# Gated cross-attention, then six layers of windowed self-attention and gated feed-forward

A Trainium2 kernel in Tile, and a series of changes to it. Each change is traced through the code, then its result is given.

The first phase loops over eight sequences: it normalises `x`, forms q, k and v on TensorE, runs a 16-head softmax over the context, and leaves the gated sum in `x1[b]` and a normalised, transposed, half-shifted copy in `st[b]`. The second phase runs six layers over `st[b]`: `project` computes rotary, normalised q and k, `attend` computes masked attention in two tiles of 128 tokens, and `feed_forward` treats two sequences at a time. VectorE and ScalarE empty PSUM, GpSimd takes SBUF-only products, and the next layer's weights load into the other `wpool` slot. A last loop transposes `st[b]` back, applies the tanh gate, adds `x1[b]` and stores `res`. The order between engines comes from the recorded reads and writes of each tile and from the slot counts of each tag.

## The inputs

The reference program's inputs, by name, type and shape:

~~~text
x: float32 [8, 256, 128]
ctx_1024: float32 [8, 256, 128]
g_xattn: float32 [1]
g_ffn: float32 [1]
L0_xattn_Wq: float32 [128, 128]
L0_xattn_bq: float32 [128]
L0_xattn_Wk: float32 [128, 128]
L0_xattn_bk: float32 [128]
L0_xattn_Wv: float32 [128, 128]
L0_xattn_bv: float32 [128]
L0_xattn_Wo: float32 [128, 128]
L0_xattn_bo: float32 [128]
L0_ffn_Wqkv: float32 [6, 128, 3072]
L0_ffn_q_scale: float32 [6, 64]
L0_ffn_k_scale: float32 [6, 64]
L0_ffn_Wo: float32 [6, 1024, 128]
L0_ffn_ln_g: float32 [6, 128]
L0_ffn_ln_b: float32 [6, 128]
L0_ffn_W1: float32 [6, 128, 682]
L0_ffn_b1: float32 [6, 682]
L0_ffn_W2: float32 [6, 341, 128]
L0_ffn_b2: float32 [6, 128]
~~~

## The kernel

This version passes the check below.

~~~python
from contextlib import ExitStack
import numpy as np
import concourse.bass as bass
import concourse.tile as tile
from concourse import mybir
from concourse.masks import make_identity
from concourse._compat import with_exitstack
F32 = mybir.dt.float32
BF16 = mybir.dt.bfloat16
I32 = mybir.dt.int32
AF = mybir.ActivationFunctionType
ALU = mybir.AluOpType
AX = mybir.AxisListType
PSUM = bass.MemoryType.PSUM
P = 128
B, T, D = 8, 256, 128
NT = T // P
XH, XD = 16, 8
DEPTH, HEADS, DH, WIN = 6, 16, 64, 32
INNER = HEADS * DH
NPAIR = HEADS // 2
FF = int(D * 4 * 2 / 3)
FCH = [(0, 128), (128, 128), (256, FF - 256)]
EPS = 1e-5
MASKED = -1e30
@with_exitstack
def tile_gated_block(ctx: ExitStack, tc: tile.TileContext, a: dict, out: bass.AP):
    nc = tc.nc
    const = ctx.enter_context(tc.tile_pool(name="const", bufs=1))
    state = ctx.enter_context(tc.tile_pool(name="state", bufs=1))
    wpool = ctx.enter_context(tc.tile_pool(name="weights", bufs=2))
    small = ctx.enter_context(tc.tile_pool(name="small", bufs=4))
    ident = const.tile([P, P], F32, name="ident")
    make_identity(nc, ident)
    ident_b = const.tile([P, P], BF16, name="ident_b")
    nc.vector.tensor_copy(ident_b, ident)
    half_neg = const.tile([P, 2 * HEADS], F32, name="half_neg")
    nc.gpsimd.memset(half_neg, -0.5)
    gate = {}
    for n in ("g_xattn", "g_ffn"):
        raw = const.tile([P, 1], F32, name=f"raw_{n}")
        nc.gpsimd.dma_start(raw, a[n].partition_broadcast(P))
        gate[n] = const.tile([P, 1], F32, name=f"tanh_{n}")
        nc.scalar.activation(gate[n], raw, AF.Tanh)
    def load_const(name, shape, src, dtype=F32):
        t = const.tile(shape, dtype, name=name)
        nc.gpsimd.dma_start(t, src)
        return t
    rope = {
        n: load_const(n, [P, NT, DH], a[n].rearrange("(t p) d -> p t d", p=P))
        for n in ("c_cos_q", "c_sin_q", "c_cos_k", "c_sin_k")
    }
    mask = load_const("mask", [P, WIN + P], a["c_mask"], BF16)
    mask_own = const.tile([P, 4, P], BF16, name="mask_own")
    mask_ext = const.tile([P, 3, WIN + P], BF16, name="mask_ext")
    for i in range(4):
        nc.vector.tensor_copy(mask_own[:, i, :], mask[:, WIN:])
    for i in range(3):
        nc.vector.tensor_copy(mask_ext[:, i, :], mask)
    qk_scale = {
        n: load_const(n, [P, DEPTH, DH], a[f"L0_ffn_{n}"].partition_broadcast(P))
        for n in ("q_scale", "k_scale")
    }
    with nc.allow_non_contiguous_dma(reason="small vectors onto partitions"):
        ln_g = load_const("ln_g", [P, DEPTH], a["L0_ffn_ln_g"].rearrange("l p -> p l"))
        ln_b = load_const("ln_b", [P, DEPTH], a["L0_ffn_ln_b"].rearrange("l p -> p l"))
        b2 = load_const("b2", [P, DEPTH], a["L0_ffn_b2"].rearrange("l p -> p l"))
        b1 = const.tile([P, 2, 3, DEPTH], F32, name="b1")
        for s in range(2):
            for c, (o, n) in enumerate(FCH):
                nc.gpsimd.dma_start(
                    b1[:n, s, c, :],
                    a["L0_ffn_b1"][:, s * FF + o : s * FF + o + n].rearrange("l p -> p l"),
                )
    x1 = [state.tile([P, NT, D], F32, name=f"x1_{b}") for b in range(B)]
    st = [state.tile([P, T + 1], F32, name=f"st_{b}") for b in range(B)]
    for b in range(B):
        nc.gpsimd.memset(st[b][64:, 0:1], 0.0)
    def inverse_sqrt(x, least):
        x = x.rearrange("p i h -> p (i h)")
        y = small.tile([P, 2 * HEADS], F32, tag="rn", name="rn")
        t = small.tile([P, 2 * HEADS], F32, tag="rn_t", name="rn_t")
        nc.vector.tensor_scalar(x, x, least, None, ALU.max)
        yi = y.bitcast(I32)
        nc.vector.tensor_scalar(yi, x.bitcast(I32), 1, None, ALU.logical_shift_right)
        nc.vector.tensor_scalar(yi, yi, -1.0, float(0x5F3759DF), ALU.mult, ALU.add)
        for _ in range(3):
            nc.vector.tensor_tensor(t, x, y, ALU.mult)
            nc.vector.scalar_tensor_tensor(t, t, -0.5, y, ALU.mult, ALU.mult)
            nc.vector.scalar_tensor_tensor(y, t, 1.5, y, ALU.add, ALU.mult)
        return y.rearrange("p (i h) -> p i h", i=2)
    def layer_norm(dst, srcs, tag):
        n = len(srcs)
        mv = small.tile([P, n, 2], F32, tag=f"mv{tag}", name="mv")
        for i, s in enumerate(srcs):
            stats = small.tile([P, 6], F32, tag="stats", name="stats")
            nc.vector.bn_stats(stats, s)
            nc.vector.bn_aggr(mv[:, i, :], stats)
        rstd = small.tile([P, n], F32, tag=f"rstd{tag}", name="rstd")
        nc.vector.tensor_scalar(rstd, mv[:, :, 1], EPS, None, ALU.add)
        nc.gpsimd.tensor_tensor(rstd, rstd, half_neg[:, :n], ALU.pow)
        for i, s in enumerate(srcs):
            nc.vector.tensor_scalar(
                dst[:, i, :], s, mv[:, i, 0:1], rstd[:, i : i + 1], ALU.subtract, ALU.mult
            )
    def load_layer(l):
        w = {}
        w["qkv"] = wpool.tile([P, 3 * INNER], F32, tag="qkv", name="w_qkv")
        for i in range(3):
            nc.sync.dma_start(
                w["qkv"][:, i * INNER : (i + 1) * INNER],
                a["L0_ffn_Wqkv"][l][:, i * INNER : (i + 1) * INNER],
            )
        w["o"] = wpool.tile([P, NPAIR, D], F32, tag="o", name="w_o")
        nc.sync.dma_start(w["o"], a["L0_ffn_Wo"][l].rearrange("(c p) d -> p c d", p=P))
        w["1"] = wpool.tile([P, 2 * FF], F32, tag="w1", name="w_1")
        nc.sync.dma_start(w["1"], a["L0_ffn_W1"][l])
        w["2"] = wpool.tile([P, 3, D], F32, tag="w2", name="w_2")
        for c, (o, n) in enumerate(FCH):
            nc.sync.dma_start(w["2"][:n, c, :], a["L0_ffn_W2"][l][o : o + n, :])
        for s in ("q", "k"):
            sc = qk_scale[f"{s}_scale"][:, l : l + 1, :]
            for n in ("cos", "sin"):
                w[n + s] = wpool.tile([P, NT, DH], F32, tag=n + s, name=n + s)
            nc.gpsimd.tensor_tensor(
                w["cos" + s], rope[f"c_cos_{s}"], sc.to_broadcast([P, NT, DH]), ALU.mult
            )
            for lo, hi in ((0, 32), (32, 0)):
                nc.gpsimd.tensor_tensor(
                    w["sin" + s][:, :, lo : lo + 32],
                    rope[f"c_sin_{s}"][:, :, lo : lo + 32],
                    sc[:, :, hi : hi + 32].to_broadcast([P, NT, 32]),
                    ALU.mult,
                )
        return w
    with ExitStack() as c1:
        xc = c1.enter_context(tc.tile_pool(name="x_const", bufs=1))
        io = c1.enter_context(tc.tile_pool(name="x_io", bufs=2))
        wk = c1.enter_context(tc.tile_pool(name="x_work", bufs=2))
        pp = c1.enter_context(tc.tile_pool(name="x_probs", bufs=4))
        ps_s = c1.enter_context(tc.tile_pool(name="x_ps_s", bufs=3, space=PSUM))
        ps_t = c1.enter_context(tc.tile_pool(name="x_ps_t", bufs=2, space=PSUM))
        ps_o = c1.enter_context(tc.tile_pool(name="x_ps_o", bufs=1, space=PSUM))
        ps_m = c1.enter_context(tc.tile_pool(name="x_ps_m", bufs=2, space=PSUM))
        w_nat = {}
        for n in ("Wq", "Wk", "Wv", "Wo"):
            w_nat[n] = xc.tile([P, D], F32, name=f"nat_{n}")
            nc.sync.dma_start(w_nat[n], a[f"L0_xattn_{n}"])
        bias_pad = {}
        for n in ("bq", "bk"):
            bias_pad[n] = xc.tile([P, 4], F32, name=f"pad_{n}")
            nc.vector.memset(bias_pad[n], 0.0)
            src = a[f"L0_xattn_{n}"].rearrange("(g j i) -> j i g", j=4, i=XD)
            for j in range(4):
                nc.gpsimd.dma_start(bias_pad[n][32 * j : 32 * j + XD, :], src[j])
        bias_row = {}
        for n in ("bv", "bo"):
            bias_row[n] = xc.tile([P, D], F32, name=f"row_{n}")
            nc.gpsimd.dma_start(bias_row[n], a[f"L0_xattn_{n}"].partition_broadcast(P))
        w_t = {}
        for n in ("Wq", "Wk", "Wv", "Wo"):
            pt = ps_m.tile([P, D], F32, tag="m", name="pw")
            nc.tensor.transpose(pt, w_nat[n], ident)
            if n in ("Wq", "Wk"):
                w_t[n] = xc.tile([P, 4, 4, 32], F32, name=f"t_{n}")
                nc.vector.memset(w_t[n], 0.0)
                nc.vector.tensor_copy(
                    w_t[n][:, :, :, 0:XD], pt.rearrange("p (g j i) -> p g j i", g=4, j=4)
                )
            else:
                w_t[n] = xc.tile([P, D], F32, name=f"t_{n}")
                nc.vector.tensor_copy(w_t[n], pt)
        for b in range(B):
            xin = io.tile([P, NT, D], F32, tag="xin", name="xin")
            cin = io.tile([P, NT, D], F32, tag="cin", name="cin")
            nc.sync.dma_start(xin, a["x"][b].rearrange("(t p) d -> p t d", p=P))
            nc.sync.dma_start(cin, a["ctx_1024"][b].rearrange("(t p) d -> p t d", p=P))
            if b == 0:
                w = load_layer(0)
            y = wk.tile([P, NT, D], F32, tag="y", name="y")
            layer_norm(y, [xin[:, t, :] for t in range(NT)], "x")
            act_t = {}
            for n, src in (("y", y), ("c", cin)):
                pt = ps_m.tile([P, T], F32, tag="m", name="pt")
                for t in range(NT):
                    nc.tensor.transpose(pt[:, t * P : (t + 1) * P], src[:, t, :], ident)
                act_t[n] = wk.tile([P, T], F32, tag=f"{n}T", name=f"{n}T")
                nc.scalar.copy(act_t[n], pt)
            qT = wk.tile([P, 4, T], F32, tag="qT", name="qT")
            kT = wk.tile([P, 4, T], F32, tag="kT", name="kT")
            for g2 in range(2):
                for dst, wn, src, bias in (
                    (qT, "Wq", "y", "bq"),
                    (kT, "Wk", "c", "bk"),
                ):
                    pm = ps_m.tile([P, 2, T], F32, tag="m", name="pm")
                    for i in range(2):
                        g = 2 * g2 + i
                        nc.tensor.matmul(
                            pm[:, i, :],
                            w_t[wn][:, g].rearrange("p j i -> p (j i)"),
                            act_t[src],
                            start=True,
                            stop=True,
                        )
                    for i in range(2):
                        g = 2 * g2 + i
                        if dst is qT:
                            nc.vector.tensor_scalar(
                                qT[:, g, :], pm[:, i, :], bias_pad[bias][:, g : g + 1],
                                XD ** -0.5, ALU.add, ALU.mult,
                            )
                        else:
                            nc.vector.tensor_scalar(
                                kT[:, g, :], pm[:, i, :], bias_pad[bias][:, g : g + 1],
                                None, ALU.add,
                            )
            v = wk.tile([P, NT, D], F32, tag="v", name="v")
            pm = ps_m.tile([P, NT, D], F32, tag="m", name="pv")
            for t in range(NT):
                nc.tensor.matmul(
                    pm[:, t, :], act_t["c"][:, t * P : (t + 1) * P], w_t["Wv"],
                    start=True, stop=True,
                )
            nc.vector.tensor_tensor(
                v, pm, bias_row["bv"].unsqueeze(1).to_broadcast([P, NT, D]), ALU.add
            )
            y2 = wk.tile([P, NT, D], F32, tag="y2", name="y2")
            for t in range(NT):
                nmax = small.tile([P, 4, 4], F32, tag="x_nmax", name="nmax")
                sums = small.tile([P, 4, 4], F32, tag="x_sums", name="sums")
                po = ps_o.tile([P, XH, XD], F32, tag="o", name="po")
                def scores(g0, j):
                    pss = ps_s.tile([P, 2, T], F32, tag="s", name="pss")
                    for i in range(2):
                        nc.tensor.matmul(
                            pss[:, i, :],
                            qT[32 * j : 32 * j + XD, g0 + i, t * P : (t + 1) * P],
                            kT[32 * j : 32 * j + XD, g0 + i, :],
                            start=True,
                            stop=True,
                        )
                    nc.vector.tensor_reduce(
                        nmax[:, g0 : g0 + 2, j], pss, AX.X, ALU.max, negate=True
                    )
                    pr = pp.tile([P, 2, T], F32, tag="pr", name="pr")
                    for i in range(2):
                        nc.scalar.activation(
                            pr[:, i, :], pss[:, i, :], AF.Exp,
                            bias=nmax[:, g0 + i, j : j + 1],
                            accum_out=sums[:, g0 + i, j : j + 1],
                        )
                    return pr
                def values(g0, j, pr, on_act):
                    ptr = ps_t.tile([P, 2, NT, P], F32, tag="t", name="ptr")
                    for i in range(2):
                        for kt in range(NT):
                            nc.tensor.transpose(
                                ptr[:, i, kt, :], pr[:, i, kt * P : (kt + 1) * P], ident
                            )
                    prT = pp.tile([P, 2, NT, P], F32, tag="prT", name="prT")
                    if on_act:
                        nc.scalar.copy(prT, ptr)
                    else:
                        nc.vector.tensor_copy(prT, ptr)
                    for i in range(2):
                        h = 4 * (g0 + i) + j
                        for kt in range(NT):
                            nc.tensor.matmul(
                                po[:, h, :], prT[:, i, kt, :],
                                v[:, kt, h * XD : (h + 1) * XD],
                                start=(kt == 0), stop=(kt == NT - 1),
                            )
                order = [(g0, j) for g0 in (0, 2) for j in range(4)]
                pend = []
                for n, (g0, j) in enumerate(order):
                    pend.append((g0, j, scores(g0, j), n % 4 == 0))
                    if len(pend) > 2:
                        values(*pend.pop(0))
                for p in pend:
                    values(*p)
                rs = small.tile([P, XH], F32, tag="x_rs", name="rs")
                nc.vector.reciprocal(rs, sums.rearrange("p g j -> p (g j)"))
                o = wk.tile([P, XH, XD], F32, tag="o", name="o")
                nc.vector.tensor_tensor(
                    o, po, rs.unsqueeze(2).to_broadcast([P, XH, XD]), ALU.mult
                )
                pt = ps_m.tile([P, P], F32, tag="m", name="pot")
                nc.tensor.transpose(pt, o.rearrange("p h d -> p (h d)"), ident)
                oT = wk.tile([P, P], F32, tag="oT", name="oT")
                nc.scalar.copy(oT, pt)
                pm = ps_m.tile([P, D], F32, tag="m", name="pout")
                nc.tensor.matmul(pm, oT, w_t["Wo"], start=True, stop=True)
                att = wk.tile([P, D], F32, tag="att", name="att")
                nc.vector.tensor_tensor(att, pm, bias_row["bo"], ALU.add)
                nc.vector.scalar_tensor_tensor(
                    x1[b][:, t, :], att, gate["g_xattn"], xin[:, t, :], ALU.mult, ALU.add
                )
            layer_norm(y2, [x1[b][:, t, :] for t in range(NT)], "x")
            pt = ps_m.tile([P, T], F32, tag="m", name="pst")
            for t in range(NT):
                nc.tensor.transpose(pt[:, t * P : (t + 1) * P], y2[:, t, :], ident)
            nc.vector.tensor_copy(st[b][0:64, 0:T], pt[0:64, :])
            nc.vector.tensor_copy(st[b][64:128, 1 : T + 1], pt[64:128, :])
    wk = ctx.enter_context(tc.tile_pool(name="work", bufs=2))
    tmp = ctx.enter_context(tc.tile_pool(name="tmp", bufs=2))
    pp = ctx.enter_context(tc.tile_pool(name="probs", bufs=4))
    ps_big = ctx.enter_context(tc.tile_pool(name="ps_big", bufs=2, space=PSUM))
    ps_s = ctx.enter_context(tc.tile_pool(name="ps_s", bufs=2, space=PSUM))
    ps_m = ctx.enter_context(tc.tile_pool(name="ps_m", bufs=2, space=PSUM))
    def add_to_stream(b, pm, bias=None):
        for lo, c in ((0, 0), (64, 1)):
            s = st[b][lo : lo + 64, c : c + T]
            if bias is None:
                nc.vector.tensor_tensor(s, pm[lo : lo + 64, :], s, ALU.add)
            else:
                nc.vector.scalar_tensor_tensor(
                    s, pm[lo : lo + 64, :], bias[lo : lo + 64, :], s, ALU.add, ALU.add
                )
    def project(b, t, w, qT, kT, v):
        xs = st[b][:, t * P : (t + 1) * P]
        ss = small.tile([P, 2, HEADS], F32, tag="ss", name="ss")
        rot = []
        for i, s in enumerate(("q", "k")):
            pj = ps_big.tile([P, HEADS, DH], F32, tag="big", name="pj")
            for c in range(2):
                o = i * INNER + c * 512
                nc.tensor.matmul(
                    pj[:, c * 8 : (c + 1) * 8, :], xs, w["qkv"][:, o : o + 512],
                    start=True, stop=True,
                )
            sq = tmp.tile([P, HEADS, DH], F32, tag="sq", name="sq")
            nc.scalar.activation(sq, pj, AF.Square)
            u = tmp.tile([P, HEADS, DH], F32, tag="u", name="u", bufs=3)
            r = tmp.tile([P, HEADS, DH], F32, tag="r", name="r")
            nc.vector.tensor_tensor(
                u, pj, w["cos" + s][:, t : t + 1, :].to_broadcast([P, HEADS, DH]), ALU.mult
            )
            for lo, hi in ((0, 32), (32, 0)):
                nc.vector.tensor_tensor(
                    r[:, :, lo : lo + 32], pj[:, :, hi : hi + 32],
                    w["sin" + s][:, t : t + 1, lo : lo + 32].to_broadcast([P, HEADS, 32]),
                    ALU.mult,
                )
            nc.vector.tensor_reduce(ss[:, i, :], sq, AX.X, ALU.add)
            nc.gpsimd.tensor_tensor(u, u, r, ALU.add)
            rot.append(u)
        pj = ps_big.tile([P, INNER], F32, tag="big", name="pj")
        for c in range(2):
            o = 2 * INNER + c * 512
            nc.tensor.matmul(
                pj[:, c * 512 : (c + 1) * 512], xs, w["qkv"][:, o : o + 512],
                start=True, stop=True,
            )
        nc.scalar.copy(v[:, t, :], pj)
        rn = inverse_sqrt(ss, 1e-24)
        for i, (eng, dst) in enumerate(((nc.vector, qT), (nc.vector, kT))):
            u = rot[i]
            eng.tensor_tensor(
                u, u, rn[:, i, :].unsqueeze(2).to_broadcast([P, HEADS, DH]), ALU.mult
            )
            uf = u.rearrange("p h d -> p (h d)")
            for c4 in range(2):
                pt = ps_m.tile([P, 4, P], F32, tag="m", name="pqt")
                for c in range(4):
                    cc = c4 * 4 + c
                    nc.tensor.transpose(pt[:, c, :], uf[:, cc * P : (cc + 1) * P], ident)
                nc.scalar.copy(dst[:, c4 * 4 : c4 * 4 + 4, t * P : (t + 1) * P], pt)
    GROUPS = (
        [[0, 2, 4, 6], [1, 3, 5, 7], [8, 10, 12, 14], [9, 11, 13, 15]],
        [[0, 2, 4], [1, 3, 5], [6, 8, 10], [7, 9, 11], [12, 14], [13, 15]],
    )
    def attend(b, t, qT, kT, v, vc, oT):
        nk = P if t == 0 else P + WIN
        k0 = 0 if t == 0 else P - WIN
        msk = mask_own if t == 0 else mask_ext
        nmax = small.tile([P, HEADS], F32, tag="nmax", name="nmax")
        sums = small.tile([P, HEADS], F32, tag="sums", name="sums")
        rs = small.tile([P, HEADS], F32, tag="rs", name="rs")
        prT = wk.tile([P, HEADS, P], F32, tag="prT", name="prT", bufs=1)
        prTc = None
        if t:
            prTc = wk.tile([WIN, HEADS, WIN], F32, tag="prTc", name="prTc", bufs=1)
        def scores(hs):
            n, h0 = len(hs), hs[0]
            sl = slice(h0, h0 + 2 * n - 1, 2)
            r0 = (h0 % 2) * DH
            pss = ps_s.tile([P, 4 * P], F32, tag="s", name="pss")
            pss = pss[:, : n * nk].rearrange("p (h k) -> p h k", k=nk)
            nc.tensor.matmul(pss, ident_b, msk[:, :n, :], start=True, stop=False)
            for i, h in enumerate(hs):
                nc.tensor.matmul(
                    pss[:, i, :],
                    qT[r0 : r0 + DH, h // 2, t * P : (t + 1) * P],
                    kT[r0 : r0 + DH, h // 2, k0 : k0 + nk],
                    start=False,
                    stop=(i == n - 1),
                )
            nc.vector.tensor_reduce(nmax[:, sl], pss, AX.X, ALU.max, negate=True)
            pr = pp.tile([P, 4 * P], F32, tag="pr", name="pr")
            pr = pr[:, : n * nk].rearrange("p (h k) -> p h k", k=nk)
            for i, h in enumerate(hs):
                nc.scalar.activation(
                    pr[:, i, :], pss[:, i, :], AF.Exp,
                    bias=nmax[:, h : h + 1], accum_out=sums[:, h : h + 1],
                )
            nc.vector.reciprocal(rs[:, sl], sums[:, sl])
            nc.gpsimd.tensor_tensor(
                pr, pr, rs[:, sl].unsqueeze(2).to_broadcast([P, n, nk]), ALU.mult
            )
            return pr
        def transposed(hs, pr):
            n, h0 = len(hs), hs[0]
            sl = slice(h0, h0 + 2 * n - 1, 2)
            pt = ps_m.tile([P, 4, P], F32, tag="m", name="ppt")
            for i in range(n):
                nc.tensor.transpose(pt[:, i, :], pr[:, i, nk - P :], ident)
            nc.vector.tensor_copy(prT[:, sl, :], pt[:, :n, :])
            if t:
                nc.vector.transpose(prTc[:, sl, :], pr[:WIN, :, :WIN])
        pend = []
        for hs in GROUPS[t]:
            pend.append((hs, scores(hs)))
            if len(pend) > 2:
                transposed(*pend.pop(0))
        for p in pend:
            transposed(*p)
        for c4 in range(2):
            po = ps_m.tile([P, 4, P], F32, tag="m", name="po")
            for c in range(4):
                for par in range(2):
                    h = 2 * (c4 * 4 + c) + par
                    o = po[par * DH : (par + 1) * DH, c, :]
                    nc.tensor.matmul(
                        o, v[:, t, h * DH : (h + 1) * DH], prT[:, h, :],
                        start=True, stop=(t == 0),
                    )
                    if t:
                        nc.tensor.matmul(
                            o[:, :WIN], vc[:, h * DH : (h + 1) * DH], prTc[:, h, :],
                            start=False, stop=True,
                        )
            nc.scalar.copy(oT[:, c4 * 4 : c4 * 4 + 4, t * P : (t + 1) * P], po)
    def attention(b, w):
        qT = wk.tile([P, NPAIR, T], F32, tag="qT", name="qT")
        kT = wk.tile([P, NPAIR, T], F32, tag="kT", name="kT")
        v = wk.tile([P, NT, INNER], F32, tag="v", name="v")
        vc = wk.tile([WIN, INNER], F32, tag="vc", name="vc", bufs=1)
        oT = wk.tile([P, NPAIR, T], F32, tag="oT", name="oT")
        for t in range(NT):
            project(b, t, w, qT, kT, v)
            if t == 0:
                nc.sync.dma_start(vc, v[P - WIN :, 0, :])
        yield
        for t in range(NT):
            attend(b, t, qT, kT, v, vc, oT)
        pm = ps_m.tile([P, T], F32, tag="m", name="pwo")
        for c in range(NPAIR):
            nc.tensor.matmul(
                pm, w["o"][:, c, :], oT[:, c, :], start=(c == 0), stop=(c == NPAIR - 1)
            )
        add_to_stream(b, pm)
        yield
    def feed_forward(b0, l, w):
        tiles = [(b0 + i, t) for i in range(2) for t in range(NT)]
        n = len(tiles)
        px = ps_m.tile([P, n, P], F32, tag="m", name="px")
        for i, (b, t) in enumerate(tiles):
            nc.tensor.transpose(px[:, i, :], st[b][:, t * P : (t + 1) * P], ident)
        xn = wk.tile([P, n, D], F32, tag="xn", name="xn")
        layer_norm(xn, [px[:, i, :] for i in range(n)], "f")
        px = ps_m.tile([P, n, P], F32, tag="m", name="pxt")
        for i in range(n):
            nc.tensor.transpose(px[:, i, :], xn[:, i, :], ident)
        xnT = wk.tile([P, n * P], F32, tag="xnT", name="xnT")
        nc.vector.tensor_scalar(
            xnT, px.rearrange("p n t -> p (n t)"), ln_g[:, l : l + 1], ln_b[:, l : l + 1],
            ALU.mult, ALU.add,
        )
        hid = wk.tile([P, 3, n * P], F32, tag="hid", name="hid", bufs=1)
        for c, (o, m) in enumerate(FCH):
            pg = ps_s.tile([P, n * P], F32, tag="s", name="pg")
            nc.tensor.matmul(
                pg[:m], w["1"][:, FF + o : FF + o + m], xnT, start=True, stop=True
            )
            gl = tmp.tile([P, n * P], F32, tag="gl", name="gl")
            nc.scalar.activation(gl[:m], pg[:m], AF.Gelu, bias=b1[:m, 1, c, l : l + 1])
            pa = ps_s.tile([P, n * P], F32, tag="s", name="pa")
            nc.tensor.matmul(pa[:m], w["1"][:, o : o + m], xnT, start=True, stop=True)
            nc.vector.scalar_tensor_tensor(
                hid[:m, c, :], pa[:m], b1[:m, 0, c, l : l + 1], gl[:m], ALU.add, ALU.mult
            )
        pm = ps_m.tile([P, n * P], F32, tag="m", name="pw2")
        for c, (o, m) in enumerate(FCH):
            nc.tensor.matmul(
                pm, w["2"][:m, c, :], hid[:m, c, :], start=(c == 0), stop=(c == 2)
            )
        for i in range(2):
            add_to_stream(b0 + i, pm[:, i * T : (i + 1) * T], b2[:, l : l + 1])
    for l in range(DEPTH):
        w_next = load_layer(l + 1) if l + 1 < DEPTH else None
        seqs = [attention(b, w) for b in range(B)]
        for b in range(B + 1):
            if b < B:
                next(seqs[b])
            if b > 0:
                next(seqs[b - 1])
        for b0 in range(0, B, 2):
            feed_forward(b0, l, w)
        w = w_next
    for b in range(B):
        res = wk.tile([P, NT, D], F32, tag="res", name="res")
        for lo, c in ((0, 0), (64, 1)):
            pt = ps_m.tile([P, NT, 64], F32, tag="m", name="pres")
            for t in range(NT):
                nc.tensor.transpose(
                    pt[:, t, :],
                    st[b][lo : lo + 64, t * P + c : (t + 1) * P + c],
                    ident[lo : lo + 64, lo : lo + 64],
                )
            nc.vector.scalar_tensor_tensor(
                res[:, :, lo : lo + 64], pt, gate["g_ffn"], x1[b][:, :, lo : lo + 64],
                ALU.mult, ALU.add,
            )
        nc.sync.dma_start(out[b].rearrange("(t p) d -> p t d", p=P), res)
def _constants():
    f = np.float32
    half = np.arange(0, DH, 2, dtype=f)
    inv_freq = f(1.0) / f(10000.0) ** (half / f(DH))
    t = np.arange(T, dtype=f)
    freqs = t[:, None] * inv_freq[None, :]
    freqs = np.concatenate([freqs, freqs], -1)
    base = (half + f(0.4 * DH)) / f(1.4 * DH)
    power = (t - f(T // 2)) / f(WIN // 2)
    scale = base[None, :] ** power[:, None]
    scale = np.concatenate([scale, scale], -1)
    cos, sin = np.cos(freqs), np.sin(freqs)
    sin = np.concatenate([-sin[:, : DH // 2], sin[:, DH // 2 :]], -1)
    qk = f(8.0)
    i, j = np.arange(P)[:, None], np.arange(P + WIN)[None, :] - WIN
    win = i // WIN * WIN
    seen = (j <= i) & (j >= i - WIN) & (j >= win - WIN)
    mask = np.where(seen, f(0.0), f(MASKED)).astype(mybir.dt.np(BF16))
    return {
        "c_cos_q": (cos * scale * qk).astype(f),
        "c_sin_q": (sin * scale * qk).astype(f),
        "c_cos_k": (cos / scale).astype(f),
        "c_sin_k": (sin / scale).astype(f),
        "c_mask": mask,
    }
def kernel(**inputs):
    import concourse.bacc as bacc
    from concourse.bass_utils import run_bass_kernel_spmd
    arrays = {n: np.ascontiguousarray(v) for n, v in inputs.items()}
    arrays.update(_constants())
    nc = bacc.Bacc("TRN2", target_bir_lowering=False, num_devices=1)
    aps = {
        n: nc.dram_tensor(f"in_{n}", v.shape, mybir.dt.from_np(v.dtype), kind="ExternalInput").ap()
        for n, v in arrays.items()
    }
    out = nc.dram_tensor("out", (B, T, D), F32, kind="ExternalOutput").ap()
    with tile.TileContext(nc) as tc:
        tile_gated_block(tc, aps, out)
    r = run_bass_kernel_spmd(nc, [{f"in_{n}": v for n, v in arrays.items()}], core_ids=[0])
    return r.results[0]["out"]
~~~

## The check

Each version is built for the chip and then run in the instruction-level simulator with its race detector on. The run must end, and the outputs must be finite and agree with the reference within bounds. A version can fail by a data race (a PSUM bank conflict among them), a semaphore race, a deadlock, NaN or inf, wrong values, a read of memory that it has not written, or a refusal by the build. The simulator fills memory that was never written with NaN and refuses most reads of bytes that still belong to an earlier tile. Tile gives a tile its slot at its first write; tiles of one tag take their slots in the order in which the code first writes them, while other ready work may be reordered; a deadlock over slots is found when the kernel is built.

## Change 1, to the kernel above

~~~diff
--- before.py
+++ after.py
@@ -162,13 +162,13 @@
             pt = ps_m.tile([P, D], F32, tag="m", name="pw")
             nc.tensor.transpose(pt, w_nat[n], ident)
             if n in ("Wq", "Wk"):
-                w_t[n] = xc.tile([P, 4, 4, 32], F32, name=f"t_{n}")
+                w_t[n] = const.tile([P, 4, 4, 32], F32, name=f"t_{n}")
                 nc.vector.memset(w_t[n], 0.0)
                 nc.vector.tensor_copy(
                     w_t[n][:, :, :, 0:XD], pt.rearrange("p (g j i) -> p g j i", g=4, j=4)
                 )
             else:
-                w_t[n] = xc.tile([P, D], F32, name=f"t_{n}")
+                w_t[n] = const.tile([P, D], F32, name=f"t_{n}")
                 nc.vector.tensor_copy(w_t[n], pt)
         for b in range(B):
             xin = io.tile([P, NT, D], F32, tag="xin", name="xin")
~~~

The change takes the four transposed cross-attention weights in `w_t` from the pool `const` instead of `xc`. Two things are to be checked: whether each `t_{n}` tile has a slot of its own in `const` with its `bufs=1`, and whether SBUF holds the larger `const` beside the pools `work`, `tmp` and `probs` that are opened after `xc` closes.

The four names `t_Wq`, `t_Wk`, `t_Wv` and `t_Wo` are distinct, so each tile has its own slot in `const`, written before the loop over `b` and read through the cross-attention phase. Two of them take 4·4·32·4 = 2048 bytes per partition and two take 512, which adds 5120 bytes. In `xc` those bytes ended with `c1`; in `const` they last for the whole kernel.

Before any padding, `const` held 8552 bytes per partition, `state` 16416, `weights` 45392 and `small` 3456, together 73816; with the addition it is 78936. `work` needs 96256: 65536 for two slots each of `qT`, `kT`, `v` and `oT`, and 30720 for the rest. `tmp` needs 32768. The sum is 207960.

The Trainium skill's page "SBUF — State Buffer" gives about 208 KiB usable per partition, 212992 bytes, so at most 5032 remain. `probs` asks for four slots of `[P, 4 * P]` F32, 4·2048 = 8192 bytes. `work` and `tmp` fit and `probs`, opened after them, does not.

Verdict: the build refuses it.

Result: the version was refused by the build.

~~~text
ValueError: Not enough space for pool "probs" with 8 kb per partition, max_allocated=0 in MemoryType.SB. There was 4.09375 kb per partition left
  Pool allocated at kernel.py:307
  line 563, in kernel: tile_gated_block(tc, aps, out)
~~~

## Change 2, to the kernel above

~~~diff
--- before.py
+++ after.py
@@ -317,7 +317,7 @@
                 nc.vector.scalar_tensor_tensor(
                     s, pm[lo : lo + 64, :], bias[lo : lo + 64, :], s, ALU.add, ALU.add
                 )
-    def project(b, t, w, qT, kT, v):
+    def project(b, t, w, v):
         xs = st[b][:, t * P : (t + 1) * P]
         ss = small.tile([P, 2, HEADS], F32, tag="ss", name="ss")
         rot = []
@@ -329,9 +329,9 @@
                     pj[:, c * 8 : (c + 1) * 8, :], xs, w["qkv"][:, o : o + 512],
                     start=True, stop=True,
                 )
-            sq = tmp.tile([P, HEADS, DH], F32, tag="sq", name="sq")
+            sq = tmp.tile([P, HEADS, DH], F32, tag="sq", name="sq", bufs=1)
             nc.scalar.activation(sq, pj, AF.Square)
-            u = tmp.tile([P, HEADS, DH], F32, tag="u", name="u", bufs=3)
+            u = tmp.tile([P, HEADS, DH], F32, tag="u", name="u", bufs=4)
             r = tmp.tile([P, HEADS, DH], F32, tag="r", name="r")
             nc.vector.tensor_tensor(
                 u, pj, w["cos" + s][:, t : t + 1, :].to_broadcast([P, HEADS, DH]), ALU.mult
@@ -354,6 +354,8 @@
             )
         nc.scalar.copy(v[:, t, :], pj)
         rn = inverse_sqrt(ss, 1e-24)
+        return rot, rn
+    def turn(t, rot, rn, qT, kT):
         for i, (eng, dst) in enumerate(((nc.vector, qT), (nc.vector, kT))):
             u = rot[i]
             eng.tensor_tensor(
@@ -441,26 +443,40 @@
                             start=False, stop=True,
                         )
             nc.scalar.copy(oT[:, c4 * 4 : c4 * 4 + 4, t * P : (t + 1) * P], po)
-    def attention(b, w):
-        qT = wk.tile([P, NPAIR, T], F32, tag="qT", name="qT")
-        kT = wk.tile([P, NPAIR, T], F32, tag="kT", name="kT")
-        v = wk.tile([P, NT, INNER], F32, tag="v", name="v")
-        vc = wk.tile([WIN, INNER], F32, tag="vc", name="vc", bufs=1)
-        oT = wk.tile([P, NPAIR, T], F32, tag="oT", name="oT")
-        for t in range(NT):
-            project(b, t, w, qT, kT, v)
-            if t == 0:
-                nc.sync.dma_start(vc, v[P - WIN :, 0, :])
-        yield
-        for t in range(NT):
-            attend(b, t, qT, kT, v, vc, oT)
-        pm = ps_m.tile([P, T], F32, tag="m", name="pwo")
-        for c in range(NPAIR):
-            nc.tensor.matmul(
-                pm, w["o"][:, c, :], oT[:, c, :], start=(c == 0), stop=(c == NPAIR - 1)
-            )
-        add_to_stream(b, pm)
-        yield
+    def attention_layer(w):
+        tiles = [(b, t) for b in range(B) for t in range(NT)]
+        seq, rots = {}, {}
+        for s in range(len(tiles) + 2):
+            if s < len(tiles):
+                b, t = tiles[s]
+                if t == 0:
+                    seq[b] = {
+                        "v": wk.tile([P, NT, INNER], F32, tag="v", name="v"),
+                        "vc": wk.tile([WIN, INNER], F32, tag="vc", name="vc"),
+                    }
+                rots[b, t] = project(b, t, w, seq[b]["v"])
+                if t == 0:
+                    nc.sync.dma_start(seq[b]["vc"], seq[b]["v"][P - WIN :, 0, :])
+            if s >= 2:
+                b, t = tiles[s - 2]
+                q = seq[b]
+                if t == 0:
+                    q["oT"] = wk.tile([P, NPAIR, T], F32, tag="oT", name="oT", bufs=1)
+                attend(b, t, q["qT"], q["kT"], q["v"], q["vc"], q["oT"])
+                if t == NT - 1:
+                    pm = ps_m.tile([P, T], F32, tag="m", name="pwo")
+                    for c in range(NPAIR):
+                        nc.tensor.matmul(
+                            pm, w["o"][:, c, :], q["oT"][:, c, :],
+                            start=(c == 0), stop=(c == NPAIR - 1),
+                        )
+                    add_to_stream(b, pm)
+            if 1 <= s <= len(tiles):
+                b, t = tiles[s - 1]
+                if t == 0:
+                    seq[b]["qT"] = wk.tile([P, NPAIR, T], F32, tag="qT", name="qT")
+                    seq[b]["kT"] = wk.tile([P, NPAIR, T], F32, tag="kT", name="kT")
+                turn(t, *rots.pop((b, t)), seq[b]["qT"], seq[b]["kT"])
     def feed_forward(b0, l, w):
         tiles = [(b0 + i, t) for i in range(2) for t in range(NT)]
         n = len(tiles)
@@ -499,12 +515,7 @@
             add_to_stream(b0 + i, pm[:, i * T : (i + 1) * T], b2[:, l : l + 1])
     for l in range(DEPTH):
         w_next = load_layer(l + 1) if l + 1 < DEPTH else None
-        seqs = [attention(b, w) for b in range(B)]
-        for b in range(B + 1):
-            if b < B:
-                next(seqs[b])
-            if b > 0:
-                next(seqs[b - 1])
+        attention_layer(w)
         for b0 in range(0, B, 2):
             feed_forward(b0, l, w)
         w = w_next
~~~

The change splits `project` into `project` and `turn`, replaces the per-sequence generators with `attention_layer`, which staggers three stages over all tiles, and alters several `bufs` counts. Two things are to be checked: whether the four `u` slots hold every `rot` tile until its `turn` has read it, and whether two slots each of `v`, `vc`, `qT` and `kT` last until `attend` finishes with them.

Step `s` runs `project` on tile `s`, `attend` on tile `s - 2` and then `turn` on tile `s - 1`. Each `project` first-writes two `u` tiles, so with `bufs=4` it takes the slots of tile `s - 2`. Their last readers are the transposes in `turn` for that tile, which stand in step `s - 1` and wait on nothing from step `s`. `rn` has four slots and one use per `project`, and `sq` is reduced in its own loop trip, so one slot serves.

Sequence `b` first-writes `v` and `vc` in step 2b and `qT` and `kT` in step 2b+1. `attend` for `t` 0 in step 2b+2 reads only columns 0 to 127; for `t` 1 in step 2b+3 it also reads the half that `turn` wrote in step 2b+2. Sequence b+2 takes the slots again in steps 2b+4 and 2b+5, after that last reader.

The single `oT` is last read in step 2b+3 and next written in 2b+4. `add_to_stream` follows both projections of `b`. SBUF use falls by 4096 bytes per partition, so the pools fit.

Verdict: it passes the check.

Result: the version passed the check.

## Change 3, to the kernel above

~~~diff
--- before.py
+++ after.py
@@ -519,8 +519,7 @@
                     ident[lo : lo + 64, lo : lo + 64],
                 )
             nc.vector.scalar_tensor_tensor(
-                res[:, :, lo : lo + 64], pt, gate["g_ffn"], x1[b][:, :, lo : lo + 64],
-                ALU.mult, ALU.add,
+                res[:, t, :], pt, gate["g_ffn"], x1[b][:, t, :], ALU.mult, ALU.add
             )
         nc.sync.dma_start(out[b].rearrange("(t p) d -> p t d", p=P), res)
 def _constants():
~~~

The change makes the final `scalar_tensor_tensor` address `res` and `x1[b]` by `t` over the full width, leaving the loops and `pt` as they were. Two things are to be checked: whether every element of `res` is written before the DMA to `out` reads it, and whether `pt` matches `res[:, t, :]` and `x1[b][:, t, :]` in shape and contents.

The `scalar_tensor_tensor` stands after the inner `for t in range(NT):` and inside the loop over `lo, c`. With `NT` equal to 2, `t` is 1 whenever it is reached. It runs twice per `b`, for `lo` 0 and `lo` 64, and both times its destination `res[:, t, :]` is `res[:, 1, :]`, 128 of the 256 elements per partition. Row 0 of `res` has no writer. `nc.sync.dma_start(out[b].rearrange("(t p) d -> p t d", p=P), res)` then reads both rows, so 128 elements per partition are read that were not written. On a chip those would be old bytes stored into `out`.

`pt` is `[P, NT, 64]`, also 128 elements per partition, so the counts agree with `res[:, 1, :]` and `x1[b][:, 1, :]`. The contents do not: the first 64 are 64 features of token tile 0 and the last 64 the same features of token tile 1, while the other two operands hold 128 features of token tile 1.

That second fault gives wrong values, which only the comparison of outputs would show. The DMA's read for `b` 0 comes before that comparison, so the unwritten row is met first.

Verdict: it reads memory that it has not written, or goes out of bounds.

Result: the version read memory that it had not written, or went out of bounds.

~~~text
RuntimeError: Attempt to read data for sbuf tensor res_24312 (id: 2894) accessed memory that's partially uninitialized
~~~

## Change 4, to the kernel above

~~~diff
--- before.py
+++ after.py
@@ -7,7 +7,6 @@
 from concourse._compat import with_exitstack
 F32 = mybir.dt.float32
 BF16 = mybir.dt.bfloat16
-I32 = mybir.dt.int32
 AF = mybir.ActivationFunctionType
 ALU = mybir.AluOpType
 AX = mybir.AxisListType
@@ -76,19 +75,6 @@
     st = [state.tile([P, T + 1], F32, name=f"st_{b}") for b in range(B)]
     for b in range(B):
         nc.gpsimd.memset(st[b][64:, 0:1], 0.0)
-    def inverse_sqrt(x, least):
-        x = x.rearrange("p i h -> p (i h)")
-        y = small.tile([P, 2 * HEADS], F32, tag="rn", name="rn")
-        t = small.tile([P, 2 * HEADS], F32, tag="rn_t", name="rn_t")
-        nc.vector.tensor_scalar(x, x, least, None, ALU.max)
-        yi = y.bitcast(I32)
-        nc.vector.tensor_scalar(yi, x.bitcast(I32), 1, None, ALU.logical_shift_right)
-        nc.vector.tensor_scalar(yi, yi, -1.0, float(0x5F3759DF), ALU.mult, ALU.add)
-        for _ in range(3):
-            nc.vector.tensor_tensor(t, x, y, ALU.mult)
-            nc.vector.scalar_tensor_tensor(t, t, -0.5, y, ALU.mult, ALU.mult)
-            nc.vector.scalar_tensor_tensor(y, t, 1.5, y, ALU.add, ALU.mult)
-        return y.rearrange("p (i h) -> p i h", i=2)
     def layer_norm(dst, srcs, tag):
         n = len(srcs)
         mv = small.tile([P, n, 2], F32, tag=f"mv{tag}", name="mv")
@@ -353,8 +339,12 @@
                 start=True, stop=True,
             )
         nc.scalar.copy(v[:, t, :], pj)
-        rn = inverse_sqrt(ss, 1e-24)
-        for i, (eng, dst) in enumerate(((nc.vector, qT), (nc.vector, kT))):
+        rn = small.tile([P, 2, HEADS], F32, tag="rn", name="rn")
+        nc.vector.tensor_scalar(rn, ss, 1e-24, None, ALU.max)
+        nc.gpsimd.tensor_tensor(
+            rn, rn, half_neg.rearrange("p (i h) -> p i h", i=2), ALU.pow
+        )
+        for i, (eng, dst) in enumerate(((nc.gpsimd, qT), (nc.vector, kT))):
             u = rot[i]
             eng.tensor_tensor(
                 u, u, rn[:, i, :].unsqueeze(2).to_broadcast([P, HEADS, DH]), ALU.mult
~~~

The change replaces `inverse_sqrt` with a clamp and a GpSimd `ALU.pow` into `rn`, removes `I32`, and moves the scaling of the q tile to GpSimd. Two things are to be checked: whether `rn` equals the inverse square root of the clamped `ss` for both halves of `half_neg`, and whether the transposes of `u` wait for the GpSimd product.

`tensor_reduce` fills `ss[:, i, :]` for `i` 0 and 1, so all 32 columns are written before `nc.vector.tensor_scalar(rn, ss, 1e-24, None, ALU.max)` reads them. That line writes all of `rn`, and the GpSimd `ALU.pow` then rewrites it in place. `half_neg` is `[P, 2 * HEADS]`, set to -0.5 throughout by one memset, so the rearranged view supplies -0.5 to columns 0 to 15 for q and 16 to 31 for k. The clamp keeps the base at or above 1e-24, a normal fp32 number whose power is 1e12, so the result is finite and equals the inverse square root. `I32` served only `inverse_sqrt`, which goes with it.

For q, `eng` is `nc.gpsimd`. Its operands `u` and `rn` lie in SBUF, which GpSimd can reach; PSUM it could not. The product writes `u`, and `uf` is a view of that same tile, so the recorded write and the eight TensorE transposes reading `uf` form a read-after-write pair with a semaphore between the engines. The product itself follows the GpSimd add into `u` and the `pow` into `rn` through the same tracking.

Verdict: it passes the check.

Result: the version passed the check.

## Change 5, on top of change 4

~~~diff
--- before.py
+++ after.py
@@ -7,6 +7,7 @@
 from concourse._compat import with_exitstack
 F32 = mybir.dt.float32
 BF16 = mybir.dt.bfloat16
+I32 = mybir.dt.int32
 AF = mybir.ActivationFunctionType
 ALU = mybir.AluOpType
 AX = mybir.AxisListType
@@ -509,8 +510,7 @@
                     ident[lo : lo + 64, lo : lo + 64],
                 )
             nc.vector.scalar_tensor_tensor(
-                res[:, :, lo : lo + 64], pt, gate["g_ffn"], x1[b][:, :, lo : lo + 64],
-                ALU.mult, ALU.add,
+                res[:, t, :], pt, gate["g_ffn"], x1[b][:, t, :], ALU.mult, ALU.add
             )
         nc.sync.dma_start(out[b].rearrange("(t p) d -> p t d", p=P), res)
 def _constants():
~~~

The change restores the `I32` definition and makes the final `scalar_tensor_tensor` address `res` and `x1[b]` by `t` over the full width. Two things are to be checked: whether both `t` rows of `res` are written before the DMA to `out` reads them, and whether `pt`, shaped `[P, NT, 64]`, agrees with `res[:, t, :]` in shape and contents.

Inside the loop over `lo, c`, the `scalar_tensor_tensor` follows the whole of `for t in range(NT):`, whose two trips leave `t` at 1. Its two executions per `b` therefore share one destination, `res[:, 1, :]`; the second overwrites the 128 elements per partition of the first. `res` is `[P, NT, D]`, 256 elements per partition, and elements 0 to 127, the row `t` = 0, receive nothing. The store to `out[b]` takes all of `res` as its source, so it reads that unwritten row at `b` = 0. A chip would store old bytes there.

Against `res[:, 1, :]` and `x1[b][:, 1, :]`, `pt` has the right number of elements, 2·64 = 128. Its elements 0 to 63 come from the transpose for token tile 0 and 64 to 127 from token tile 1, both for the 64 features starting at `lo`, whereas `x1[b][:, 1, :]` runs over 128 features of token tile 1.

This pairing is a second fault, one of values, and shows only when outputs are compared; the read by the store precedes that. The restored `I32` is used by no instruction.

Verdict: it reads memory that it has not written, or goes out of bounds.

Result: the version read memory that it had not written, or went out of bounds.

~~~text
RuntimeError: Attempt to read data for sbuf tensor res_23256 (id: 2798) accessed memory that's partially uninitialized
~~~

## Change 6, on top of change 4

~~~diff
--- before.py
+++ after.py
@@ -500,11 +500,11 @@
         w = w_next
     for b in range(B):
         res = wk.tile([P, NT, D], F32, tag="res", name="res")
-        for lo, c in ((0, 0), (64, 1)):
-            pt = ps_m.tile([P, NT, 64], F32, tag="m", name="pres")
-            for t in range(NT):
+        for t in range(NT):
+            pt = ps_m.tile([P, D], F32, tag="m", name="pres")
+            for lo, c in ((0, 0), (64, 1)):
                 nc.tensor.transpose(
-                    pt[:, t, :],
+                    pt[:, lo : lo + 64],
                     st[b][lo : lo + 64, t * P + c : (t + 1) * P + c],
                     ident[lo : lo + 64, lo : lo + 64],
                 )
~~~

The change swaps the two loops of the output stage, so that `pt` becomes `[P, D]` and gathers both stream halves for one `t`, with the `scalar_tensor_tensor` text kept. Two things are to be checked: whether `res[:, :, lo : lo + 64]` covers all of `res` over the new outer loop, and whether `pt` agrees with that slice in shape and contents.

The inner loop over `lo, c` ends with `lo` at 64, so each of the two executions of `scalar_tensor_tensor` writes `res[:, :, 64 : 128]` and leaves columns 0 to 63 unwritten for the later store. `pt` is `[P, D]`, 128 features of one `t`, against a `[P, 2, 64]` slice over both; the counts agree and the contents do not. Both are faults, but both lie after the transposes.

For `lo` 0 the transpose reads `st[b]` and `ident` at partitions 0 to 63; for `lo` 64 it reads them at 64 to 127. These are two row tiles of the array in one tiling mode. Their outputs, `pt[:, 0:64]` and `pt[:, 64:128]`, each cover all 128 partitions of a 512-byte tile, which lies in one PSUM bank.

Both are TensorE instructions, which get queue order only, so no wait stands between the two, and TensorE runs different row tiles concurrently. The Trainium skill's page "PSUM — Partial Sum Buffer" says that such writes to one bank and quadrant collide, with an error from 4 fp32 columns. Here there are 64, at `b` 0 and `t` 0, before any vector line reads `pt`.

Verdict: it fails with a data race.

Result: the version failed with a data race.

~~~text
PsumBankConflict: PSUM bank conflict (core 0): PE WRITE(pres_23257) and the earlier PE WRITE(pres_23257) both use PSUM bank 7, partitions 0-31, and nothing orders them: the earlier instruction is PE instruction #10684 and engine PE is only synchronized with PE instructions through #10682. PSUM collision: two Tensor Engine matmuls from different row tiles (stationary operands at SBUF partitions 0 and 64, tiling mode 64x128) write the same PSUM bank quadrant (partitions 0-127 and 0-127) without ordering. The PE array runs different row tiles of one tiling mode concurrently; on trn2 this is NRT error 1004 (PSUM_COLLISION) at 4 or more fp32 columns per matmul and silently wrong sums at 1-2 columns. Order the two with a semaphore wait, or put them on different banks. (neuron-cc's scheduler fences such pairs, in a pass concourse does not run; Tile serializes the accesses to each PSUM bank.)
[cut]
~~~

## Change 7, on top of change 4

~~~diff
--- before.py
+++ after.py
@@ -244,7 +244,7 @@
                             nc.tensor.transpose(
                                 ptr[:, i, kt, :], pr[:, i, kt * P : (kt + 1) * P], ident
                             )
-                    prT = pp.tile([P, 2, NT, P], F32, tag="prT", name="prT")
+                    prT = pp.tile([P, 2, NT, P], F32, tag="prT", name="prT", bufs=1)
                     if on_act:
                         nc.scalar.copy(prT, ptr)
                     else:
@@ -294,6 +294,36 @@
     ps_big = ctx.enter_context(tc.tile_pool(name="ps_big", bufs=2, space=PSUM))
     ps_s = ctx.enter_context(tc.tile_pool(name="ps_s", bufs=2, space=PSUM))
     ps_m = ctx.enter_context(tc.tile_pool(name="ps_m", bufs=2, space=PSUM))
+    def load_layer(l):
+        w = {}
+        w["qkv"] = wpool.tile([P, 3 * INNER], F32, tag="qkv", name="w_qkv")
+        for i in range(3):
+            nc.sync.dma_start(
+                w["qkv"][:, i * INNER : (i + 1) * INNER],
+                a["L0_ffn_Wqkv"][l][:, i * INNER : (i + 1) * INNER],
+            )
+        w["o"] = wpool.tile([P, NPAIR, D], F32, tag="o", name="w_o")
+        nc.sync.dma_start(w["o"], a["L0_ffn_Wo"][l].rearrange("(c p) d -> p c d", p=P))
+        w["1"] = wpool.tile([P, 2 * FF], F32, tag="w1", name="w_1")
+        nc.sync.dma_start(w["1"], a["L0_ffn_W1"][l])
+        w["2"] = wpool.tile([P, 3, D], F32, tag="w2", name="w_2")
+        for c, (o, n) in enumerate(FCH):
+            nc.sync.dma_start(w["2"][:n, c, :], a["L0_ffn_W2"][l][o : o + n, :])
+        for s in ("q", "k"):
+            sc = qk_scale[f"{s}_scale"][:, l : l + 1, :]
+            for n in ("cos", "sin"):
+                w[n + s] = wpool.tile([P, NT, DH], F32, tag=n + s, name=n + s)
+            nc.gpsimd.tensor_tensor(
+                w["cos" + s], rope[f"c_cos_{s}"], sc.to_broadcast([P, NT, DH]), ALU.mult
+            )
+            for lo, hi in ((0, 32), (32, 0)):
+                nc.gpsimd.tensor_tensor(
+                    w["sin" + s][:, :, lo : lo + 32],
+                    rope[f"c_sin_{s}"][:, :, lo : lo + 32],
+                    sc[:, :, hi : hi + 32].to_broadcast([P, NT, 32]),
+                    ALU.mult,
+                )
+        return w
     def add_to_stream(b, pm, bias=None):
         for lo, c in ((0, 0), (64, 1)):
             s = st[b][lo : lo + 64, c : c + T]
~~~

The change gives the cross-attention `prT` one slot and adds a second, later definition of `load_layer`. Two things are to be checked: whether the `po` matmuls of one `values` call can release `prT` before the next call's copy needs it, and whether both `load_layer` definitions fill the same `wpool` tags alike, with each call finding a definition already bound.

Each `values` call copies `ptr` into `prT` and then issues four matmuls that read it into `po`. With `bufs=1` the next call's copy, on ScalarE or VectorE, must wait until those four have finished. They need `prT`, `v`, written before the loop over `t`, and `po`, whose single slot in `ps_o` is freed by the earlier product into `o`; none needs the next copy. The next call's transposes write the other of two `ptr` slots, and a `ptr` slot is freed by its copy alone. Copy n+1 waits on matmuls n, those on copy n, and that on matmuls n-1, so the chain runs back to the first call and no circle forms.

The first `load_layer` is bound before `if b == 0:` calls `load_layer(0)`. The second is bound after the PSUM pools of the second phase open and before the loop over `l` calls `load_layer(l + 1)`. Both bodies write the tags `qkv`, `o`, `w1`, `w2` and the four `cos` and `sin` tags with equal shapes and sources. `wpool` has two slots per tag, and layer l+1 takes those of layer l-1, whose attention and `feed_forward` stand earlier in the code.

Verdict: it passes the check.

Result: the version passed the check.

## Change 8, to the kernel above

~~~diff
--- before.py
+++ after.py
@@ -510,11 +510,11 @@
         w = w_next
     for b in range(B):
         res = wk.tile([P, NT, D], F32, tag="res", name="res")
-        for lo, c in ((0, 0), (64, 1)):
-            pt = ps_m.tile([P, NT, 64], F32, tag="m", name="pres")
-            for t in range(NT):
+        for t in range(NT):
+            pt = ps_m.tile([P, D], F32, tag="m", name="pres")
+            for lo, c in ((0, 0), (64, 1)):
                 nc.tensor.transpose(
-                    pt[:, t, :],
+                    pt[:, lo : lo + 64],
                     st[b][lo : lo + 64, t * P + c : (t + 1) * P + c],
                     ident[lo : lo + 64, lo : lo + 64],
                 )
~~~

The change makes `t` the outer loop of the output stage and transposes both halves of `st[b]` into one `[P, D]` tile `pt`, keeping the `scalar_tensor_tensor` as printed. Two things are to be checked: whether the value of `lo` at the `scalar_tensor_tensor` lets every column of `res` be written, and whether `pt` corresponds to `x1[b][:, :, lo : lo + 64]` element by element.

At the `scalar_tensor_tensor`, the loop over `lo, c` has finished, so `lo` is 64 on both trips of `t`. Only `res[:, :, 64 : 128]` is written, and columns 0 to 63 of both rows reach the store unwritten. `pt` now holds 128 features of a single token tile, while `x1[b][:, :, lo : lo + 64]` holds 64 features of two, so equal counts pair different elements. Neither line is the first to go wrong.

Earlier in the same trip, two transposes fill `pt`. The first takes its operands at partitions 0 to 63 and writes `pt[:, 0:64]`; the second takes them at 64 to 127 and writes `pt[:, 64:128]`. A `[P, D]` F32 tile is 512 bytes per partition, inside one 2 KiB bank, and both outputs span all four quadrants.

Both are TensorE instructions, which get queue order only, so no wait stands between them, and matmuls of different row tiles of one tiling mode, as these two are, overlap on the array. By the Trainium skill's page "PSUM — Partial Sum Buffer", two such TensorE writes to one bank and quadrant collide; 64 columns exceed the 4 that raise the error. This pair at `b` 0 precedes the store that would read unwritten columns.

Verdict: it fails with a data race.

Result: the version failed with a data race.

~~~text
PsumBankConflict: PSUM bank conflict (core 0): PE WRITE(pres_24313) and the earlier PE WRITE(pres_24313) both use PSUM bank 6, partitions 0-31, and nothing orders them: the earlier instruction is PE instruction #10684 and engine PE is only synchronized with PE instructions through #10682. PSUM collision: two Tensor Engine matmuls from different row tiles (stationary operands at SBUF partitions 0 and 64, tiling mode 64x128) write the same PSUM bank quadrant (partitions 0-127 and 0-127) without ordering. The PE array runs different row tiles of one tiling mode concurrently; on trn2 this is NRT error 1004 (PSUM_COLLISION) at 4 or more fp32 columns per matmul and silently wrong sums at 1-2 columns. Order the two with a semaphore wait, or put them on different banks. (neuron-cc's scheduler fences such pairs, in a pass concourse does not run; Tile serializes the accesses to each PSUM bank.)
[cut]
~~~
